# A change to a kernel

A Trainium2 kernel in raw Bass. Each change is traced through the code before it is run; then its result is given, and at the end why.

## The inputs

From the reference program:

~~~python
kernel_name = 'mk_perceiver_d1_seqx_r8_b17c1d'
~~~

The reference program's inputs, by name, type and shape:

~~~text
x: float32 [2, 128, 128]
ctx_1024: float32 [2, 2048, 128]
L0_xattn_Wq: float32 [128, 128]
L0_xattn_bq: float32 [128]
L0_xattn_Wk: float32 [128, 128]
L0_xattn_bk: float32 [128]
L0_xattn_Wv: float32 [128, 128]
L0_xattn_bv: float32 [128]
L0_xattn_Wo: float32 [128, 128]
L0_xattn_bo: float32 [128]
L0_attn_qkv_w: float32 [384, 128]
L0_attn_proj_w: float32 [128, 128]
L0_attn_proj_b: float32 [128]
L0_attn_slopes: float32 [16]
L0_ffn_keys: float32 [16, 128]
L0_ffn_w1: float32 [16, 512, 128]
L0_ffn_b1: float32 [16, 512]
L0_ffn_w2: float32 [16, 128, 512]
L0_ffn_b2: float32 [16, 128]
L0_ffn_rw: float32 [16, 128]
L0_ffn_rb: float32 [16]
~~~

## The kernel

This version passes the check below.

~~~python
import math
import numpy as np
import concourse.bass as bass
from concourse import mybir
from contextlib import ExitStack
B, S, D, H = 2, 128, 128, 16
DK = D // H
CTX = 2048
E, F, TOP = 16, 512, 4
FC = F // 128
NK = CTX // 128
PAIRS = H // 2
GH = 4
NG = H // GH
HALF = 64
M_ROWS = 3
TERM0 = 16
TERMS = [(0, 0), (0, 1), (0, 2), (1, 0), (1, 1), (2, 0)]
K_RUNS = [(0, 3), (3, 2), (5, 1)]
SCALE = DK ** -0.5
LN_EPS = 1e-5
CLIP = 1e-12
MAX_BIAS = 8.0
ONES2 = 0x3F803F80
def build(nc, x, ctxT, wq, wk, wv, wo, bqk, bv, bo, qkvw, projw, projb, slopes,
          keysT, w1, b1, w2, b2, rwT, rb, ident_in, blocks_in, rot_in, dist_in, tri_in, quart_in, sumrow_in, sel3_in, out):
    fp32, bf16, i32 = mybir.dt.float32, mybir.dt.bfloat16, mybir.dt.int32
    ALU, ACT, AX = mybir.AluOpType, mybir.ActivationFunctionType, mybir.AxisListType
    with ExitStack() as es:
        def sb(name, shape, dt=fp32):
            return es.enter_context(nc.sbuf_tensor(name, shape, dt))
        def sem(name):
            return es.enter_context(nc.semaphore(name))
        ident = sb("ident", [128, 128])
        identb = sb("identb", [128, 128], bf16)
        blocks = sb("blocks", [128, H])
        blocksb = sb("blocksb", [128, H], bf16)
        rot = sb("rot", [128, 2, DK])
        dist = sb("dist", [128, 128])
        tri = sb("tri", [128, E, E])
        quart = sb("quart", [128, GH])
        sumrow = sb("sumrow", [128, GH])
        xs = sb("xs", [128, B, D])
        cT = sb("cT", [128, B, CTX])
        wqs, wks, wvs, wos = (sb(n, [128, 128]) for n in ("wqs", "wks", "wvs", "wos"))
        qkvs = sb("qkvs", [128, 3 * D])
        projs = sb("projs", [128, D])
        cols = sb("cols", [128, 2])
        bvB, boB, pbB, slB = (sb(n, [128, w]) for n, w in (("bvB", D), ("boB", D), ("pbB", D), ("slB", H)))
        w1s = sb("w1s", [128, E * F])
        b1s = sb("b1s", [128, E * FC])
        b2s = sb("b2s", [E, D])
        keys_s, rw_s = sb("keys_s", [128, E]), sb("rw_s", [128, E])
        rb_s = sb("rb_s", [1, E])
        kst = sb("kst", [128, B, PAIRS, CTX], bf16)
        kf = sb("kf", [128, CTX])
        kr = sb("kr", [128, 2, 1024])
        kmx = sb("kmx", [128, B * H])
        vau = sb("vau", [128, B * NK, H, DK + 1])
        qst = sb("qst", [128, PAIRS, 2, B * S], bf16)
        qf = sb("qf", [128, B * S])
        qr = sb("qr", [128, B * S])
        qp = sb("qp", [128, len(TERMS), B * S], bf16)
        NE = 4
        ex = sb("ex", [128, NE, 512])
        mx2 = sb("mx2", [128, B, H, 2])
        mx = sb("mx", [128, B, H])
        ngm = sb("ngm", [128, GH])
        ngr = sb("ngr", [128, GH])
        mpad = sb("mpad", [128, 2, GH // 2, 128], bf16)
        oS = sb("oS", [128, B, 512])
        zero = sb("zero", [128, 8])
        expo = sb("expo", [128, 64])
        st = sb("st", [128, B, 6])
        mv = sb("mv", [128, B, 2])
        rstd = sb("rstd", [128, B])
        xn = sb("xn", [128, B, D])
        xT = sb("xT", [128, B * S])
        rec = sb("rec", [128, B, H])
        cn = sb("cn", [128, B, D])
        cnT = sb("cnT", [128, B * S])
        qsq = sb("qsq", [128, B * S])
        blbk = sb("blbk", [128, H])
        kmaxc = sb("kmaxc", [B * H, 1])
        kbc = sb("kbc", [B * H, 128])
        count = sb("count", [128, 1])
        fk = sb("fk", [128, 2, 128], bf16)
        fq = sb("fq", [128, 2, 2, 128], bf16)
        fv = sb("fv", [128, GH, DK + 1])
        fo = sb("fo", [128, 128])
        facc = sb("facc", [128, 128])
        sm = sb("sm", [128, B, H])
        sl8 = sb("sl8", [128, H])
        qT = sb("qT", [128, B, 128])
        neg = sb("neg", [128, 128])
        gk = sb("gk", [128, E])
        ksq2 = sb("ksq2", [128, E])
        lg = sb("lg", [128, B, E])
        lmx = sb("lmx", [128, B])
        rk = sb("rk", [128, B, E])
        wr = sb("wr", [128, B, E])
        wsum = sb("wsum", [128, B])
        wT = sb("wT", [E, B * S])
        sel3 = sb("sel3", [3 * E, E])
        sel3b = sb("sel3b", [3 * E, E], bf16)
        wr3 = sb("wr3", [128, B, 3, E], bf16)
        wrr = sb("wrr", [128, B, E])
        w3T = sb("w3T", [3 * E, B * S], bf16)
        nrm = sb("nrm", [128, B, H])
        qbk = sb("qbk", [128, B, H])
        sumq = sb("sumq", [128, B, H])
        low = sb("low", [128, B, H])
        bad = sb("bad", [128, 1])
        onec = sb("onec", [128, 128])
        flag = sb("flag", [1, 1], i32)
        parts_d = nc.dram_tensor("parts_d", [2 * B, 2, 3, DK * PAIRS, 1024], bf16).ap()
        qparts_d = nc.dram_tensor("qparts_d", [2, len(TERMS), DK * PAIRS, B * S], bf16).ap()
        kflat = kst[:].rearrange("p b r k -> p (b r k)").bitcast(fp32)
        w2s = kflat[:, 0:E * FC * D].rearrange("p (n d) -> p n d", d=D)
        sc = [kflat[:, 10240 + 2048 * i:12288 + 2048 * i].rearrange("p (h k) -> p h k", h=H) for i in range(B)]
        pT = [cT[:, b, :].rearrange("p (h k) -> p h k", h=H) for b in range(B)]
        cflat = cT[:].rearrange("p b k -> p (b k)")
        rope = [kflat[:, 8192 + 512 * n:8704 + 512 * n].rearrange("p (b n) -> p b n", b=B) for n in range(3)]
        rankw = [kflat[:, 10240 + 512 * n:10752 + 512 * n].rearrange("p (b e f) -> p b e f", b=B, e=E) for n in range(2)]
        kq = ex[:, 0:B, :].rearrange("p b (h k) -> p b h k", h=GH)
        xsq = qsq
        yT = kflat[:, 12288:12544]
        fe, fC = kr[:, 0, 0:512], kr[:, 0, 512:1024]
        kp = w1s[:, 0:6144].bitcast(bf16).rearrange("p (n t k) -> p n t k", n=2 * B, t=3)
        ksq = ex[:].rearrange("p n k -> p (n k)").bitcast(bf16).rearrange("p (n k) -> p n k", n=2 * NG)
        kfs = [kf[:], w1s[:, 6144:8192]]
        alibi = kf[:].rearrange("p (h k) -> p h k", h=H)
        hid = [cflat[:, 1024 * i:1024 * (i + 1)].rearrange("p (f t) -> p f t", f=FC) for i in range(4)]
        ps = es.enter_context(nc.psum_tensor("ps", [128, 8, 512], fp32))
        d_x, d_w, d_wq, d_wv, d_q, d_wt, d_w2, d_out, d_const, d_bl, d_bv = (sem("d_" + n) for n in (
            "x", "w", "wq", "wv", "q", "wt", "w2", "out", "const", "bl", "bv"))
        d_c = [sem(f"d_c{n}") for n in range(2 * B)]
        d_kb = [sem(f"d_kb{n}") for n in range(2 * B)]
        d_kd = [sem(f"d_kd{n}") for n in range(2 * B)]
        d_qd = sem("d_qd")
        d_fg, d_fc, d_fs = sem("d_fg"), sem("d_fc"), sem("d_fs")
        s = {n: sem("s_" + n) for n in (
            "dve", "pool", "act", "pe", "init", "rstd", "xn", "xT", "xTc", "q", "qf", "qparts", "kproj", "kfe", "kcast", "kr", "kparts",
            "ksq", "kn", "kmx", "v", "vau", "unitA", "redA", "mpad", "mT", "mrow", "scB", "exp", "pv",
            "blk", "kmxT", "ones", "v2", "zb", "va", "selb", "wp3", "w3c", "xe", "nrm", "redn", "lowa", "okc", "tab", "alibi", "qkv", "rope", "qkT", "qkTc", "s2", "sc2", "ex2", "pT", "pTd", "pTa",
            "pv2", "cn2", "gprep", "lgt", "lgs", "rex", "wts", "wTp", "wTc", "up", "gelu", "wb", "mul", "down", "y", "yc", "yt",
            "f_C", "f_Cc", "f_sc", "f_ex", "f_max", "f_pv", "f_add", "f_end", "f_clr",
            "oS", "oT", "bnd", "low", "cnt", "flag", "cn", "cnT", "cnTc", "o", "x1")}
        block = es.enter_context(nc.Block())
        def units():
            return [(8 * g + GH * f + j, g // NG, GH * (g % NG) + j, f)
                    for g in range(B * NG) for f in range(2) for j in range(GH)]
        UNITS = units()
        def turn_bank(g):
            return 7 if g <= NG else 6
        N_CONST = 17
        LEAD = 2
        LAG = 2
        kst_v = kst[:].rearrange("p b r k -> p (b r) k")
        vau_v = vau[:].rearrange("p c h d -> p (c h) d")
        oS_v = oS[:].rearrange("p b n -> p (b n)")
        def bad_rows(eng):
            eng.wait_ge(s["flag"], 1)
            return eng.value_load(flag[0:1, 0:1], min_val=0, max_val=128)
        def clip_moves(sp):
            with sp.If(bad_rows(sp)):
                with sp.Fori(0, B) as b:
                    with sp.Fori(0, NG) as n:
                        g = b * NG + n
                        for r in range(2):
                            sp.dma_start(fq[:, r], qst[:, bass.ds(2 * n + r, 1), :, bass.ds(b * S, S)]
                                         .rearrange("p r a n -> p (r a) n")).then_inc(d_fg, 16)
                        sp.dma_start(fo[:], oS_v[:, bass.ds(128 * g, 128)]).then_inc(d_fg, 16)
                        with sp.Fori(0, NK) as c:
                            it = g * NK + c
                            sp.wait_ge(s["f_pv"], it + 1)
                            sp.dma_start(fk[:], kst_v[:, bass.ds(2 * g, 2), bass.ds(128 * c, 128)]).then_inc(d_fc, 16)
                            sp.dma_start(fv[:], vau_v[:, bass.ds((b * NK + c) * H + n * GH, GH), :]).then_inc(d_fc, 16)
                        sp.wait_ge(s["f_add"], (g + 1) * NK)
                        sp.dma_start(oS_v[:, bass.ds(128 * g, 128)], facc[:]).then_inc(d_fs, 16)
                sp.wait_ge(d_fs, B * NG * 16)
                sp.wait_ge(s["f_end"], 1)
        @block.sync
        def _(sp):
            sp.dma_start(wks[:], wk).then_inc(d_w, 16)
            sp.dma_start(cT[:, 0, 0:1024], ctxT[0, :, 0:1024]).then_inc(d_c[0], 16)
            sp.dma_start(xs[:], x.rearrange("b s d -> s b d")).then_inc(d_x, 16)
            sp.dma_start(cols[:, 0:2], bqk).then_inc(d_w, 16)
            sp.dma_start(ident[:], ident_in).then_inc(d_x, 16)
            sp.dma_start(wqs[:], wq).then_inc(d_wq, 16)
            sp.dma_start(cT[:, 0, 1024:CTX], ctxT[0, :, 1024:CTX]).then_inc(d_c[1], 16)
            sp.dma_start(cT[:, 1, 0:1024], ctxT[1, :, 0:1024]).then_inc(d_c[2], 16)
            sp.dma_start(wvs[:], wv).then_inc(d_wv, 16)
            sp.dma_start(cT[:, 1, 1024:CTX], ctxT[1, :, 1024:CTX]).then_inc(d_c[3], 16)
            def parts_out(n):
                sp.wait_ge(s["kparts"], n + 1)
                for a in range(2):
                    sp.dma_start(parts_d[n, a].rearrange("t r n -> r t n"), kp[HALF * a:HALF * a + HALF, n]).then_inc(d_kd[n], 16)
            def stack(n):
                b, k0 = n // 2, 1024 * (n % 2)
                sp.wait_ge(s["ones"], n + 1)
                sp.wait_ge(d_kd[n], 32)
                for a in range(2):
                    for t0, m in K_RUNS:
                        r0 = HALF * a + TERM0 + DK * t0
                        sp.dma_start(kst[r0:r0 + DK * m, b, :, k0:k0 + 1024],
                                     parts_d[n, a, 0:m].rearrange("t (d p) n -> (t d) p n", d=DK)).then_inc(d_kb[n], 16)
            sp.wait_ge(s["qparts"], 1)
            for a in range(2):
                sp.dma_start(qparts_d[a].rearrange("t r n -> r t n"), qp[HALF * a:HALF * a + HALF]).then_inc(d_qd, 16)
            parts_out(0)
            sp.wait_ge(s["init"], 1)
            sp.wait_ge(d_qd, 32)
            for a in range(2):
                r0 = HALF * a + TERM0
                sp.dma_start(qst[r0:HALF * a + HALF, :, a, :],
                             qparts_d[a].rearrange("t (d p) n -> (t d) p n", d=DK)).then_inc(d_q, 16)
            for n in range(2 * B):
                if n + 1 < 2 * B:
                    parts_out(n + 1)
                stack(n)
            for n in range(2 * B):
                sp.wait_ge(d_kd[n], 32)
            for n in range(4):
                sp.dma_start(w1s[:, n * E * F // 4:(n + 1) * E * F // 4], w1[:, n * E * F // 4:(n + 1) * E * F // 4])\
                    .then_inc(d_wt, 16)
            clip_moves(sp)
            sp.wait_ge(s["scB"], B * NG * NK)
            for n in range(4):
                sp.dma_start(w2s[:, 16 * n:16 * n + 16, :], w2[:, 16 * n:16 * n + 16, :]).then_inc(d_w2, 16)
            sp.wait_ge(s["x1"], 1)
            sp.dma_start(out.rearrange("b s d -> s b d"), xs[:]).then_inc(d_out, 16)
            sp.wait_ge(d_out, 16)
        @block.gpsimd
        def _(pool):
            chain = [0]
            def link(ins):
                chain[0] += 1
                ins.then_inc(s["pool"], 1)
                pool.wait_ge(s["pool"], chain[0])
            def rstds(n):
                pool.wait_ge(s["rstd"], 2 * n + 1)
                pool.tensor_tensor(rstd[:], rstd[:], expo[:, 0:B], ALU.pow).then_inc(s["rstd"], 1)
            pool.dma_start(blocks[:], blocks_in).then_inc(d_bl, 16)
            pool.dma_start(bvB[:], bv.broadcast_to([128, D])).then_inc(d_bv, 16)
            def ones(n):
                pool.memset(kst[:, n // 2, :, 1024 * (n % 2):1024 * (n % 2) + 1024].bitcast(i32), ONES2).then_inc(s["ones"], 1)
            link(pool.memset(expo[:, 0:B], -0.5))
            link(pool.memset(expo[:, 32:64], 0.5))
            ones(0)
            rstds(0)
            for n in range(1, 2 * B):
                ones(n)
            link(pool.memset(onec[:], 1.0))
            link(pool.memset(mpad[:].bitcast(i32), 0))
            link(pool.memset(vau[:, :, :, DK:DK + 1], 1.0))
            pool.sem_inc(s["init"], 1)
            for n in range(B * NK // 4):
                if n == 0:
                    pool.wait_ge(d_bv, 16)
                pool.wait_ge(s["va"], n + 1)
                v4 = vau[:, 4 * n:4 * n + 4, :, 0:DK]
                pool.tensor_tensor(v4, v4, bvB[:].rearrange("p (h d) -> p h d", h=H).unsqueeze(1).broadcast_to([128, 4, H, DK]),
                                   ALU.add).then_inc(s["vau"], 1)
            pool.wait_ge(s["nrm"], 1)
            n32 = nrm[:].rearrange("p b h -> p (b h)")
            pool.tensor_tensor(n32, n32, expo[:, 32:64], ALU.pow).then_inc(s["nrm"], 1)
            for dst, src in ((wos[:], wo), (boB[:], bo.broadcast_to([128, D])), (qkvs[:], qkvw), (projs[:], projw),
                             (pbB[:], projb.broadcast_to([128, D])), (slB[:], slopes.broadcast_to([128, H])),
                             (rot[:], rot_in), (dist[:], dist_in), (tri[:], tri_in), (quart[:], quart_in), (sumrow[:], sumrow_in),
                             (b1s[:], b1), (b2s[:], b2), (keys_s[:], keysT), (rw_s[:], rwT), (rb_s[:], rb), (sel3[:], sel3_in)):
                pool.dma_start(dst, src).then_inc(d_const, 16)
            pool.wait_ge(d_const, 16 * N_CONST)
            link(pool.tensor_scalar(sl8[:], slB[:], MAX_BIAS, None, ALU.mult))
            pool.wait_ge(s["kparts"], 2 * B)
            link(pool.tensor_tensor(alibi, dist[:].unsqueeze(1).broadcast_to([128, H, 128]),
                                    sl8[:].unsqueeze(2).broadcast_to([128, H, 128]), ALU.mult))
            link(pool.memset(neg[:], -1.0))
            link(pool.tensor_scalar(gk[:], keys_s[:], 2.0, None, ALU.mult))
            link(pool.tensor_tensor(gk[:], gk[:], rw_s[:], ALU.add))
            link(pool.tensor_tensor(ksq2[:], keys_s[:], keys_s[:], ALU.mult))
            pool.sem_inc(s["tab"], 1)
            rstds(1)
            rstds(2)
        @block.vector
        def _(dve):
            chain = [0]
            def link(ins):
                chain[0] += 1
                ins.then_inc(s["dve"], 1)
                dve.wait_ge(s["dve"], chain[0])
            def layer_norm(n):
                for b in range(B):
                    last = dve.bn_stats(st[:, b, :], xs[:, b, :])
                link(last)
                for b in range(B):
                    last = dve.bn_aggr(mv[:, b, :], st[:, b, :])
                link(last)
                dve.tensor_scalar(rstd[:], mv[:, :, 1], LN_EPS, None, ALU.add).then_inc(s["rstd"], 1)
                dve.wait_ge(s["rstd"], 2 * n + 2)
                for b in range(B):
                    last = dve.tensor_scalar(xn[:, b, :], xs[:, b, :], mv[:, b, 0:1], rstd[:, b:b + 1],
                                             ALU.subtract, ALU.mult)
                last.then_inc(s["xn"], 1)
                dve.wait_ge(s["xT"], n + 1)
                dve.tensor_copy(xT[:], ps[:, 7, 0:B * S]).then_inc(s["xTc"], 1)
            dve.memset(qst[:].bitcast(i32), 0).then_inc(s["init"], 1)
            dve.wait_ge(d_x, 32)
            link(dve.tensor_copy(identb[:], ident[:]))
            layer_norm(0)
            dve.wait_ge(d_w, 16 * 2)
            dve.wait_ge(s["q"], 1)
            link(dve.tensor_scalar(qf[:], ps[:, 7, 0:B * S], cols[:, 0:1], None, ALU.add))
            link(dve.tensor_copy(qp[:, 0:3, :], qf[:].unsqueeze(1).broadcast_to([128, 3, B * S])))
            link(dve.tensor_tensor(qr[:], qf[:], qp[:, 0, :], ALU.subtract))
            link(dve.tensor_copy(qp[:, 3:5, :], qr[:].unsqueeze(1).broadcast_to([128, 2, B * S])))
            dve.tensor_tensor(qp[:, 5, :], qr[:], qp[:, 3, :], ALU.subtract).then_inc(s["qparts"], 1)
            dve.wait_ge(d_bl, 16)
            dve.tensor_copy(blocksb[:], blocks[:]).then_inc(s["blk"], 1)
            for n in range(2 * B):
                kn = kfs[n // 2][:, 1024 * (n % 2):1024 * (n % 2) + 1024]
                if n >= 2:
                    dve.wait_ge(s["kparts"], n - 1)
                dve.wait_ge(s["kfe"], 2 * (n + 1))
                link(dve.tensor_tensor(kr[:, n % 2], kn, kp[:, n, 0, :], ALU.subtract))
                link(dve.tensor_copy(kp[:, n, 1, :], kr[:, n % 2]))
                dve.tensor_tensor(kp[:, n, 2, :], kr[:, n % 2], kp[:, n, 1, :], ALU.subtract).then_inc(s["kparts"], 1)
            def norms_max():
                dve.wait_ge(s["kn"], 1)
                dve.tensor_reduce(out=kmx[:].rearrange("p (b h) -> p b h", b=B), in_=ps[:, 6, :].rearrange("p (b c h) -> p b h c", b=B, h=H),
                                  axis=AX.X, op=ALU.max).then_inc(s["kmx"], 1)
                dve.wait_ge(s["kmx"], 1)
                dve.memset(ps[:, 6, :], 0.0).then_inc(s["zb"], 1)
                dve.tensor_tensor(qsq[:], qf[:], qf[:], ALU.mult)
                dve.tensor_scalar(blbk[:], blocks[:], cols[:, 1:2], None, ALU.mult)
            def norms_over_all():
                dve.wait_ge(s["kmxT"], 1)
                link(dve.tensor_reduce(out=kmaxc[:], in_=ps[0:B * H, 7, 0:128], axis=AX.X, op=ALU.max))
                dve.tensor_scalar(kbc[:], kmaxc[:].broadcast_to([B * H, 128]), 1.02, None, ALU.mult).then_inc(s["bnd"], 1)
            def bound_terms():
                dve.wait_ge(s["bnd"], 2)
                bnd = [ps[:, 7, 256 + B * H * t:256 + B * H * (t + 1)].rearrange("p (b h) -> p b h", b=B) for t in range(3)]
                link(dve.tensor_copy(sumq[:], bnd[0]))
                link(dve.tensor_copy(qbk[:], bnd[2]))
                dve.tensor_tensor(nrm[:], sumq[:], bnd[1], ALU.mult).then_inc(s["nrm"], 1)
                dve.wait_ge(s["nrm"], 1)
                dve.memset(ps[:, 7, :], 0.0).then_inc(s["zb"], 1)
            def maxima(n):
                u, b, h, f = UNITS[n]
                dve.wait_ge(s["unitA"], u + 1)
                dve.tensor_reduce(out=mx2[:, b, h, f:f + 1],
                                  in_=ps[:, 2 * (u % 2):2 * (u % 2) + 2, :].rearrange("p a k -> p (a k)"),
                                  axis=AX.X, op=ALU.max).then_inc(s["redA"], 1)
                if u % 8 == 7:
                    g = u // 8
                    hs = slice(GH * (g % NG), GH * (g % NG) + GH)
                    dve.wait_ge(s["redA"], u + 1)
                    link(dve.tensor_tensor(mx[:, b, hs], mx2[:, b, hs, 0], mx2[:, b, hs, 1], ALU.max))
                    link(dve.tensor_scalar(ngm[:], mx[:, b, hs], -1.0, None, ALU.mult))
                    if g == 0:
                        dve.wait_ge(s["init"], 2)
                    m = mpad[:, g % 2].rearrange("p r (a c) -> p (r a) c", a=2)
                    link(dve.tensor_copy(m[:, :, 0], ngm[:]))
                    link(dve.tensor_tensor(ngr[:], ngm[:], m[:, :, 0], ALU.subtract))
                    link(dve.tensor_copy(m[:, :, 1], ngr[:]))
                    dve.tensor_tensor(m[:, :, 2], ngr[:], m[:, :, 1], ALU.subtract).then_inc(s["mpad"], 1)
            def rows(g):
                b, r = g // NG, 2 * (g % NG)
                dve.wait_ge(s["mT"], g + 1)
                for a in range(2):
                    last = dve.tensor_copy(
                        qst[HALF * a:HALF * a + M_ROWS, r:r + 2, a, b * S:(b + 1) * S],
                        ps[HALF * a:HALF * a + M_ROWS, turn_bank(g), 0:128].bitcast(bf16).rearrange("p (r n) -> p r n", r=2))
                last.then_inc(s["mrow"], 1)
            def normalise(b, bank, before):
                dve.wait_ge(s["oT"], before + b + 1)
                o = ps[:, bank, :].rearrange("p (n g c) -> p n g c", n=NG, g=GH)
                r4 = rec[:, b, :].rearrange("p (n g) -> p n g", n=NG)
                link(dve.reciprocal(r4, o[:, :, :, DK]))
                dve.tensor_tensor(cn[:, b, :].rearrange("p (n g d) -> p n g d", n=NG, g=GH), o[:, :, :, 0:DK],
                                  r4.unsqueeze(3).broadcast_to([128, NG, GH, DK]), ALU.mult).then_inc(s["cn"], 1)
            def sums(b):
                dve.wait_ge(s["pv"], NK * NG * (b + 1))
                dve.tensor_copy(oS[:, b, :], ps[:, 6 + b, :]).then_inc(s["oS"], 1)
            for n in range(len(UNITS)):
                maxima(n)
                if n == 2:
                    norms_max()
                if n == 4:
                    norms_over_all()
                if n == 6:
                    bound_terms()
                if n % 8 == 0 and n:
                    rows(n // 8 - 1)
                if n == 8 * NG + 8 + LEAD - 1:
                    sums(0)
            rows(B * NG - 1)
            sums(B - 1)
            dve.wait_ge(s["nrm"], 2)
            link(dve.tensor_tensor(low[:], qbk[:], nrm[:], ALU.subtract))
            link(dve.tensor_tensor(low[:], low[:], mx[:], ALU.subtract))
            dve.sem_inc(s["lowa"], 1)
            for b in range(B):
                dve.wait_ge(s["oT"], b + 1)
                link(dve.tensor_copy(sumq[:, b, :].rearrange("p (n g) -> p n g", n=NG),
                                     ps[:, 4 + b, :].rearrange("p (n g c) -> p n g c", n=NG, g=GH)[:, :, :, DK]))
            dve.wait_ge(s["okc"], 1)
            link(dve.scalar_tensor_tensor(out=qbk[:], in0=sumq[:], scalar=1.01 * CLIP, in1=nrm[:], op0=ALU.mult, op1=ALU.is_le))
            dve.tensor_reduce(out=count[:], in_=qbk[:].rearrange("p b h -> p (b h)"), axis=AX.X, op=ALU.min)\
                .then_inc(s["cnt"], 1)
            dve.wait_ge(s["cnt"], 2)
            dve.tensor_scalar(flag[:], ps[0:1, 7, 0:1], -1.0, 128.0, ALU.mult, ALU.add).then_inc(s["flag"], 1)
            with dve.If(bad_rows(dve)):
                dve.memset(facc[:], 0.0).then_inc(s["f_clr"], 1)
                with dve.Fori(0, B) as b:
                    with dve.Fori(0, NG) as n:
                        g = b * NG + n
                        dve.wait_ge(s["f_C"], g + 1)
                        dve.tensor_scalar(fC, ps[:, 2, :], CLIP, None, ALU.mult).then_inc(s["f_Cc"], 1)
                        with dve.Fori(0, NK) as c:
                            it = g * NK + c
                            dve.wait_ge(s["f_Cc"], g + 1)
                            dve.wait_ge(s["f_clr"], g + 1)
                            dve.wait_ge(s["f_ex"], it + 1)
                            dve.tensor_tensor(fe, fe, fC, ALU.max).then_inc(s["f_max"], 1)
                            dve.wait_ge(s["f_pv"], it + 2)
                            for j in range(GH):
                                q = slice(32 * j, 32 * j + DK + 1)
                                last = dve.tensor_tensor(facc[q, :], facc[q, :], ps[q, 1, 0:128], ALU.add)
                            last.then_inc(s["f_add"], 1)
                            dve.wait_ge(s["f_add"], it + 1)
                        dve.wait_ge(d_fs, (g + 1) * 16)
                        dve.memset(facc[:], 0.0).then_inc(s["f_clr"], 1)
                dve.wait_ge(s["f_end"], 1)
            for b in range(B):
                normalise(b, 4 + b, 0)
            dve.wait_ge(s["cnT"], 1)
            dve.tensor_copy(cnT[:], ps[:, 7, 0:B * S]).then_inc(s["cnTc"], 1)
            dve.wait_ge(s["o"], 1)
            dve.wait_ge(d_const, 16 * N_CONST)
            link(dve.tensor_tensor(xs[:], xs[:], boB[:].unsqueeze(1).broadcast_to([128, B, D]), ALU.add))
            link(dve.tensor_tensor(xs[:], xs[:], ps[:, 6, 0:B * D].rearrange("p (b d) -> p b d", b=B), ALU.add))
            layer_norm(1)
            for b in range(B):
                dve.wait_ge(s["qkv"], b + 1)
                qk = ps[:, 4 + b, 0:2 * D].rearrange("p (h a d) -> p h a d", h=2 * H, a=2)
                t, u, r = (rope[n][:, b, :].rearrange("p (h a d) -> p h a d", h=2 * H, a=2) for n in range(3))
                cs, sn = (rot[:, n, :].rearrange("p (a d) -> p a d", a=2) for n in range(2))
                h2 = [128, 2 * H, DK // 2]
                for a in range(2):
                    dve.tensor_tensor(t[:, :, a], qk[:, :, a], cs[:, a].unsqueeze(1).broadcast_to(h2), ALU.mult)
                    last = dve.tensor_tensor(u[:, :, a], qk[:, :, 1 - a], sn[:, a].unsqueeze(1).broadcast_to(h2), ALU.mult)
                link(last)
                dve.tensor_tensor(rope[2][:, b, :], rope[0][:, b, :], rope[1][:, b, :], ALU.add).then_inc(s["rope"], 1)
            for b in range(B):
                dve.wait_ge(s["qkT"], b + 1)
                dve.tensor_copy(qT[:, b, :], ps[:, 6 + b, 0:128])
                dve.tensor_tensor(kq[:, b], ps[:, 6 + b, 128:256].unsqueeze(1).broadcast_to([128, GH, 128]),
                                  quart[:].unsqueeze(2).broadcast_to([128, GH, 128]), ALU.mult).then_inc(s["qkTc"], 1)
            dve.wait_ge(s["tab"], 1)
            def weights_back(u):
                dve.wait_ge(s["pT"], u + 1)
                dve.tensor_copy(pT[u // NG][:, 4 * (u % NG):4 * (u % NG) + 4, :],
                                ps[:, u, :].rearrange("p (h k) -> p h k", h=4)).then_inc(s["pTd"], 1)
            for u in range(B * NG):
                b, hs = u // NG, slice(GH * (u % NG), GH * (u % NG) + GH)
                dve.wait_ge(s["s2"], u + 1)
                link(dve.scalar_tensor_tensor(out=sc[b][:, hs, :].rearrange("p h k -> p (h k)"), in0=ps[:, u, :], scalar=SCALE,
                                              in1=alibi[:, hs, :].rearrange("p h k -> p (h k)"), op0=ALU.mult, op1=ALU.add))
                link(dve.tensor_reduce(out=sm[:, b, hs], in_=sc[b][:, hs, :], axis=AX.X, op=ALU.max))
                dve.tensor_scalar(sm[:, b, hs], sm[:, b, hs], -1.0, None, ALU.mult).then_inc(s["sc2"], 1)
                if u >= 2 and u % 2 == 0:
                    weights_back(u - 2)
            weights_back(B * NG - 2)
            for b in range(B):
                dve.wait_ge(s["pv2"], b + 1)
                dve.tensor_copy(oS[:, b, :], ps[:, 4 * b, :]).then_inc(s["oS"], 1)
            for b in range(B):
                normalise(b, 4 * b + 1, B)
            dve.wait_ge(s["cnT"], 2)
            dve.tensor_copy(cnT[:], ps[:, 3, 0:B * S]).then_inc(s["cnTc"], 1)
            link(dve.tensor_tensor(xs[:], xs[:], pbB[:].unsqueeze(1).broadcast_to([128, B, D]), ALU.add))
            dve.wait_ge(s["o"], 2)
            link(dve.tensor_tensor(xs[:], xs[:], ps[:, 2, 0:B * D].rearrange("p (b d) -> p b d", b=B), ALU.add))
            layer_norm(2)
            dve.wait_ge(s["xTc"], 3)
            dve.tensor_tensor(xsq[:], xT[:], xT[:], ALU.mult).then_inc(s["lgs"], 1)
            dve.wait_ge(s["lgt"], 1)
            link(dve.tensor_copy(lg[:], ps[:, 7, 256:256 + B * E].rearrange("p (b e) -> p b e", b=B)))
            link(dve.tensor_reduce(out=lmx[:], in_=lg[:], axis=AX.X, op=ALU.max))
            dve.tensor_tensor(wr[:], lg[:], lmx[:].unsqueeze(2).broadcast_to([128, B, E]), ALU.subtract).then_inc(s["rex"], 1)
            gt, eq = rankw
            for b in range(B):
                f_ = lg[:, b].unsqueeze(1).broadcast_to([128, E, E])
                e_ = lg[:, b].unsqueeze(2).broadcast_to([128, E, E])
                dve.tensor_tensor(gt[:, b], f_, e_, ALU.is_gt)
                last = dve.tensor_tensor(eq[:, b], f_, e_, ALU.is_equal)
            link(last)
            for b in range(B):
                last = dve.tensor_tensor(eq[:, b], eq[:, b], tri[:], ALU.mult)
            link(last)
            link(dve.tensor_tensor(gt.rearrange("p b e f -> p (b e f)"), gt.rearrange("p b e f -> p (b e f)"),
                                   eq.rearrange("p b e f -> p (b e f)"), ALU.add))
            link(dve.tensor_reduce(out=rk[:], in_=gt, axis=AX.X, op=ALU.add))
            dve.wait_ge(s["rex"], 2)
            link(dve.scalar_tensor_tensor(out=wr[:], in0=rk[:], scalar=TOP - 0.5, in1=wr[:], op0=ALU.is_lt, op1=ALU.mult))
            link(dve.tensor_reduce(out=wsum[:], in_=wr[:], axis=AX.X, op=ALU.add))
            link(dve.reciprocal(wsum[:], wsum[:]))
            link(dve.tensor_tensor(wr[:], wr[:], wsum[:].unsqueeze(2).broadcast_to([128, B, E]), ALU.mult))
            link(dve.tensor_copy(wr3[:, :, 0, :], wr[:]))
            link(dve.tensor_tensor(wrr[:], wr[:], wr3[:, :, 0, :], ALU.subtract))
            link(dve.tensor_copy(wr3[:, :, 1, :], wrr[:]))
            dve.tensor_tensor(wr3[:, :, 2, :], wrr[:], wr3[:, :, 1, :], ALU.subtract).then_inc(s["wts"], 1)
            dve.wait_ge(s["wTp"], 1)
            dve.tensor_copy(w3T[:], ps[0:3 * E, 5, 0:B * S // 2].bitcast(bf16)).then_inc(s["wTc"], 1)
            dve.wait_ge(s["wTp"], 2)
            dve.tensor_copy(wT[:], ps[0:E, 7, 0:B * S]).then_inc(s["wTc"], 1)
            for e in range(E):
                dve.wait_ge(s["gelu"], FC * (e + 1))
                dve.wait_ge(s["wb"], e + 1)
                dve.tensor_tensor(hid[e % 4], hid[e % 4],
                                  ps[:, 4 + e % 2, 0:B * S].unsqueeze(1).broadcast_to([128, FC, B * S]), ALU.mult)\
                    .then_inc(s["mul"], 1)
            dve.wait_ge(s["y"], 1)
            dve.tensor_copy(yT, ps[:, 6, 0:B * S]).then_inc(s["yc"], 1)
            dve.wait_ge(s["yt"], 1)
            dve.tensor_tensor(xs[:], xs[:], ps[:, 7, 0:B * D].rearrange("p (b d) -> p b d", b=B), ALU.add).then_inc(s["x1"], 1)
        @block.scalar
        def _(act):
            act.wait_ge(s["pool"], 1)
            act.activation(zero[:, 0:B], expo[:, 0:B], ACT.Exp)
            act.wait_ge(d_w, 16 * 2)
            def k_piece(u):
                n = u // 2
                h = slice(512 * (u % 2), 512 * (u % 2) + 512)
                act.wait_ge(s["kproj"], u + 1)
                act.activation(kp[:, n, 0, h], ps[:, u % 4, :], ACT.Identity, bias=cols[:, 1:2])
                act.activation(kfs[n // 2][:, 512 * (u % 4):512 * (u % 4) + 512], ps[:, u % 4, :], ACT.Identity,
                               bias=cols[:, 1:2]).then_inc(s["kfe"], 1)
                act.activation(ksq[:, u, :], ps[:, u % 4, :], ACT.Square).then_inc(s["ksq"], 1)
            def v_piece(n):
                act.wait_ge(s["v"], n + 1)
                act.activation(vau[:, 4 * n:4 * n + 4, :, 0:DK], ps[:, 4 + n % 2, :].rearrange("p (c h d) -> p c h d", c=4, h=H),
                               ACT.Copy).then_inc(s["va"], 1)
            for n in range(B * NG + 4):
                if n < B * NG:
                    k_piece(n)
                if n >= 4:
                    v_piece(n - 4)
            for g in range(B * NG):
                for c in range(NK):
                    n = NK * g + c
                    act.wait_ge(s["scB"], n + 1)
                    if n >= NE:
                        act.wait_ge(s["pv"], n - NE + 1)
                    act.activation(ex[:, n % NE, :], ps[:, 4 + n % 2, :], ACT.Exp, scale=SCALE).then_inc(s["exp"], 1)
            act.wait_ge(s["lowa"], 1)
            act.activation(nrm[:], low[:], ACT.Exp, scale=SCALE).then_inc(s["okc"], 1)
            with act.If(bad_rows(act)):
                with act.Fori(0, B * NG * NK) as it:
                    act.wait_ge(s["f_sc"], it + 1)
                    act.activation(fe, ps[:, 0, :], ACT.Exp, scale=SCALE).then_inc(s["f_ex"], 1)
            act.wait_ge(d_const, 16 * N_CONST)
            act.activation(sel3b[:], sel3[:], ACT.Copy).then_inc(s["selb"], 1)
            for b in range(B):
                act.wait_ge(s["qkv"], b + 1)
                act.wait_ge(s["rope"], b + 1)
                act.activation(vau[:, b, :, 0:DK], ps[:, 4 + b, 2 * D:3 * D].rearrange("p (h d) -> p h d", h=H), ACT.Copy)\
                    .then_inc(s["v2"], 1)
            def weights_back(u):
                act.wait_ge(s["pT"], u + 1)
                act.activation(pT[u // NG][:, 4 * (u % NG):4 * (u % NG) + 4, :], ps[:, u, :].rearrange("p (h k) -> p h k", h=4),
                               ACT.Copy).then_inc(s["pTa"], 1)
            for u in range(B * NG):
                b = u // NG
                act.wait_ge(s["sc2"], u + 1)
                for h in range(GH * (u % NG), GH * (u % NG) + GH):
                    last = act.activation(sc[b][:, h, :], sc[b][:, h, :], ACT.Exp, bias=sm[:, b, h:h + 1])
                last.then_inc(s["ex2"], 1)
                if u >= 2 and u % 2 == 0:
                    weights_back(u - 1)
            weights_back(B * NG - 1)
            act.wait_ge(s["rex"], 1)
            act.activation(wr[:], wr[:], ACT.Exp).then_inc(s["rex"], 1)
            for e in range(E):
                if e >= 4:
                    act.wait_ge(s["down"], e - 3)
                for n in range(FC):
                    act.wait_ge(s["up"], 2 * e + n // 2 + 1)
                    act.activation(hid[e % 4][:, n, :], ps[:, (2 * e + n // 2) % 4, 256 * (n % 2):256 * (n % 2) + 256], ACT.Gelu,
                                   bias=b1s[:, FC * e + n:FC * e + n + 1]).then_inc(s["gelu"], 1)
        @block.tensor
        def _(pe):
            cTf = cT[:].rearrange("p b k -> p (b k)")
            def norms(u):
                pe.wait_ge(s["ksq"], u + 1)
                if u == 0:
                    pe.wait_ge(s["blk"], 1)
                for c in range(4):
                    c0 = H * (4 * u + c)
                    last = pe.matmul(ps[:, 6, c0:c0 + H], ksq[:, u, 128 * c:128 * c + 128], blocksb[:], start=True, stop=True)
                if u == B * NG - 1:
                    last.then_inc(s["kn"], 1)
            def norms_turned():
                pe.wait_ge(s["kmx"], 1)
                pe.transpose(ps[0:B * H, 7, 0:128], kmx[:], ident[:]).then_inc(s["kmxT"], 1)
            def bound():
                pe.wait_ge(s["bnd"], 1)
                pe.matmul(ps[:, 7, 256 + B * H:256 + 2 * B * H], kbc[:], ident[0:B * H, 0:B * H], start=True, stop=True)
                for b in range(B):
                    c0 = 256 + H * b
                    pe.matmul(ps[:, 7, c0:c0 + H], qsq[:, b * S:(b + 1) * S], blocks[:], start=True, stop=True)
                    c0 += 2 * B * H
                    last = pe.matmul(ps[:, 7, c0:c0 + H], qf[:, b * S:(b + 1) * S], blbk[:], start=True, stop=True)
                last.then_inc(s["bnd"], 1)
            def keys(u):
                pe.wait_ge(d_c[u // 2], 16)
                if u >= 4:
                    pe.wait_ge(s["ksq"], u - 3)
                pe.matmul(ps[:, u % 4, :], wks[:], cTf[:, 512 * u:512 * u + 512], start=True, stop=True)\
                    .then_inc(s["kproj"], 1)
            def vals(n):
                if n >= 2:
                    pe.wait_ge(s["va"], n - 1)
                pe.wait_ge(d_wv, 16)
                for j in range(4):
                    c = 4 * n + j
                    last = pe.matmul(ps[:, 4 + n % 2, 128 * j:128 * j + 128], cTf[:, 128 * c:128 * c + 128], wvs[:],
                                     start=True, stop=True)
                last.then_inc(s["v"], 1)
            pe.wait_ge(d_w, 16 * 2)
            keys(0)
            keys(1)
            pe.wait_ge(s["xn"], 1)
            for b in range(B):
                last = pe.transpose(ps[:, 7, b * S:(b + 1) * S], xn[:, b, :], ident[:])
            last.then_inc(s["xT"], 1)
            keys(2)
            pe.wait_ge(s["xTc"], 1)
            pe.wait_ge(d_wq, 16)
            pe.matmul(ps[:, 7, 0:B * S], wqs[:], xT[:], start=True, stop=True).then_inc(s["q"], 1)
            keys(3)
            for n in range(4):
                vals(n)
                keys(4 + n)
            def unit(n):
                u, b, h, f = UNITS[n]
                if u == 0:
                    pe.wait_ge(d_q, 32)
                    pe.wait_ge(s["ksq"], NG * B)
                if u % 32 in (0, GH):
                    pe.wait_ge(d_kb[2 * b + f], 32 * len(K_RUNS))
                if u >= 2:
                    pe.wait_ge(s["redA"], u - 1)
                for j in range(2):
                    k0 = 1024 * f + 512 * j
                    last = pe.matmul(ps[:, 2 * (u % 2) + j, :], qst[:, h // 2, h % 2, b * S:(b + 1) * S],
                                     kst[:, b, h // 2, k0:k0 + 512], start=True, stop=True)
                last.then_inc(s["unitA"], 1)
            def turn(g):
                pe.wait_ge(s["mpad"], g + 1)
                if g:
                    pe.wait_ge(s["mrow"], g)
                else:
                    pe.wait_ge(s["zb"], 2)
                if g == NG + 1:
                    pe.wait_ge(s["oS"], 1)
                for r in range(2):
                    last = pe.transpose(ps[:, turn_bank(g), 64 * r:64 * r + 64].bitcast(bf16), mpad[:, g % 2, r, :], identb[:])
                last.then_inc(s["mT"], 1)
            def scores(g, c):
                b, r = g // NG, 2 * (g % NG)
                n = NK * g + c
                if c == 0:
                    pe.wait_ge(s["mrow"], g + 1)
                if n == 0:
                    pe.wait_ge(s["va"], B * NK // 4)
                if n >= 2:
                    pe.wait_ge(s["exp"], n - 1)
                for j in range(2):
                    last = pe.matmul(ps[:, 4 + n % 2, 256 * j:256 * j + 256], kst[:, b, r + j, 128 * c:128 * c + 128],
                                     qst[:, r + j, :, b * S:(b + 1) * S], start=True, stop=True)
                last.then_inc(s["scB"], 1)
            def values(g, c):
                b, hg = g // NG, g % NG
                n = NK * g + c
                pe.wait_ge(s["exp"], n + 1)
                if g % NG == 0 and c % 4 == 0:
                    pe.wait_ge(s["vau"], NG * b + c // 4 + 1)
                if n == NK * NG:
                    pe.wait_ge(s["mrow"], NG + 1)
                for j in range(GH):
                    last = pe.matmul(ps[32 * j:32 * j + DK + 1, 6 + b, 128 * hg:128 * hg + 128],
                                     vau[:, NK * b + c, GH * hg + j, :], ex[:, n % NE, 128 * j:128 * j + 128],
                                     start=(c == 0), stop=(c == NK - 1), tile_position=(0, 32 * j))
                last.then_inc(s["pv"], 1)
            nu = 0
            def ahead(n):
                if n < len(UNITS):
                    unit(n)
                if n % 8 == 0 and n:
                    turn(n // 8 - 1)
            for nu in range(8 + LEAD):
                ahead(nu)
                if nu in (1, 2):
                    for u in range(NG * (nu - 1), NG * nu):
                        norms(u)
                if nu == 4:
                    norms_turned()
                if nu == 6:
                    bound()
                if 3 <= nu < 3 + NG:
                    vals(NG + nu - 3)
            nu = 8 + LEAD
            for g in range(B * NG):
                for c in range(NK):
                    scores(g, c)
                    if c % 2 == 0 and nu <= len(UNITS):
                        ahead(nu)
                        nu += 1
                    if NK * g + c >= LAG:
                        values(*divmod(NK * g + c - LAG, NK))
            for n in range(B * NG * NK - LAG, B * NG * NK):
                values(*divmod(n, NK))
            def turn_sums(b):
                for n in range(NG):
                    last = pe.transpose(ps[:, 4 + b, 128 * n:128 * n + 128], oS[:, b, 128 * n:128 * n + 128], ident[:])
                return last
            pe.wait_ge(s["exp"], B * NG * NK)
            for b in range(B):
                pe.wait_ge(s["oS"], b + 1)
                turn_sums(b).then_inc(s["oT"], 1)
            pe.wait_ge(s["cnt"], 1)
            pe.matmul(ps[0:1, 7, 0:1], count[:], onec[:, 0:1], start=True, stop=True).then_inc(s["cnt"], 1)
            with pe.If(bad_rows(pe)):
                pe.sem_inc(s["f_pv"], 1)
                with pe.Fori(0, B * NG) as g:
                    pe.wait_ge(d_fg, (g + 1) * 48)
                    for j in range(GH):
                        last = pe.matmul(ps[:, 2, 128 * j:128 * j + 128], sumrow[:, j:j + 1].broadcast_to([128, 128]), fo[:],
                                         start=True, stop=True)
                    last.then_inc(s["f_C"], 1)
                    with pe.Fori(0, NK) as c:
                        it = g * NK + c
                        pe.wait_ge(d_fc, (it + 1) * 32)
                        for j in range(2):
                            last = pe.matmul(ps[:, 0, 256 * j:256 * j + 256], fk[:, j, :], fq[:, j].rearrange("p a n -> p (a n)"), start=True, stop=True)
                        last.then_inc(s["f_sc"], 1)
                        pe.wait_ge(s["f_max"], it + 1)
                        for j in range(GH):
                            last = pe.matmul(ps[32 * j:32 * j + DK + 1, 1, 0:128], fv[:, j, :], fe[:, 128 * j:128 * j + 128],
                                             start=True, stop=True, tile_position=(0, 32 * j))
                        last.then_inc(s["f_pv"], 1)
                        pe.wait_ge(s["f_add"], it + 1)
                pe.wait_ge(d_fs, B * NG * 16)
                turn_sums(0)
                turn_sums(1).then_inc(s["f_end"], 1)
            pe.wait_ge(s["cn"], B)
            for b in range(B):
                last = pe.transpose(ps[:, 7, b * S:(b + 1) * S], cn[:, b, :], ident[:])
            last.then_inc(s["cnT"], 1)
            pe.wait_ge(s["cnTc"], 1)
            pe.wait_ge(d_const, 16 * N_CONST)
            for b in range(B):
                last = pe.matmul(ps[:, 6, D * b:D * b + D], cnT[:, b * S:(b + 1) * S], wos[:], start=True, stop=True)
            last.then_inc(s["o"], 1)
            def turn_norm(n):
                pe.wait_ge(s["xn"], n + 1)
                for b in range(B):
                    last = pe.transpose(ps[:, 7, b * S:(b + 1) * S], xn[:, b, :], ident[:])
                last.then_inc(s["xT"], 1)
                pe.wait_ge(s["xTc"], n + 1)
            turn_norm(1)
            for b in range(B):
                pe.matmul(ps[:, 4 + b, 0:3 * D], xT[:, b * S:(b + 1) * S], qkvs[:], start=True, stop=True).then_inc(s["qkv"], 1)
            for b in range(B):
                pe.wait_ge(s["rope"], b + 1)
                for a in range(2):
                    last = pe.transpose(ps[:, 6 + b, 128 * a:128 * a + 128], rope[2][:, b, 128 * a:128 * a + 128], ident[:])
                last.then_inc(s["qkT"], 1)
            for b in range(B):
                pe.wait_ge(s["qkTc"], B if b else 1)
                for n in range(NG):
                    r = slice(32 * n, 32 * n + 32)
                    if b == 1 and n == 0:
                        pe.wait_ge(s["v2"], B)
                    pe.matmul(ps[:, 4 * b + n, :], qT[r, b, :], kq[r, b].rearrange("p h k -> p (h k)"),
                              start=True, stop=True, tile_position=(32 * n, 0)).then_inc(s["s2"], 1)
            def attend(u):
                b, n = u // NG, u % NG
                if u % 2:
                    pe.wait_ge(s["pTa"], u // 2 + 1)
                else:
                    pe.wait_ge(s["pTd"], u // 2 + 1)
                if u == 0:
                    pe.wait_ge(s["v2"], B)
                for j in range(GH):
                    last = pe.matmul(ps[32 * j:32 * j + DK + 1, 4 * b, 128 * n:128 * n + 128], vau[:, b, GH * n + j, :],
                                     pT[b][:, GH * n + j, :], start=True, stop=True, tile_position=(0, 32 * j))
                if n == NG - 1:
                    last.then_inc(s["pv2"], 1)
            def turn_sums2(b):
                pe.wait_ge(s["oS"], B + b + 1)
                for n in range(NG):
                    last = pe.transpose(ps[:, 4 * b + 1, 128 * n:128 * n + 128], oS[:, b, 128 * n:128 * n + 128], ident[:])
                last.then_inc(s["oT"], 1)
            for u in range(B * NG):
                pe.wait_ge(s["ex2"], u + 1)
                for j in range(GH):
                    last = pe.transpose(ps[:, u, 128 * j:128 * j + 128], sc[u // NG][:, GH * (u % NG) + j, :], ident[:])
                last.then_inc(s["pT"], 1)
                if u >= 2:
                    attend(u - 2)
            attend(B * NG - 2)
            attend(B * NG - 1)
            turn_sums2(0)
            turn_sums2(1)
            pe.wait_ge(s["cn"], 2 * B)
            for b in range(B):
                last = pe.transpose(ps[:, 3, b * S:(b + 1) * S], cn[:, b, :], ident[:])
            last.then_inc(s["cnT"], 1)
            pe.wait_ge(s["cnTc"], 2)
            for b in range(B):
                last = pe.matmul(ps[:, 2, D * b:D * b + D], cnT[:, b * S:(b + 1) * S], projs[:], start=True, stop=True)
            last.then_inc(s["o"], 1)
            turn_norm(2)
            pe.wait_ge(s["tab"], 1)
            pe.wait_ge(s["selb"], 1)
            def up(e):
                if e >= 2:
                    pe.wait_ge(s["gelu"], FC * (e - 1))
                pe.wait_ge(d_wt, 16 * 4)
                for n in range(FC):
                    f0 = F * e + 128 * n
                    last = pe.matmul(ps[:, (2 * e + n // 2) % 4, 256 * (n % 2):256 * (n % 2) + 256], w1s[:, f0:f0 + 128], xT[:],
                                     start=True, stop=True)
                    if n % 2:
                        last.then_inc(s["up"], 1)
            def weights(e):
                if e >= 2:
                    pe.wait_ge(s["mul"], e - 1)
                if e == 1:
                    pe.wait_ge(s["wTc"], 2)
                pe.matmul(ps[:, 4 + e % 2, 0:B * S], sel3b[:, e:e + 1].broadcast_to([3 * E, 128]), w3T[:], start=True, stop=True)\
                    .then_inc(s["wb"], 1)
            def down(e):
                pe.wait_ge(s["mul"], e + 1)
                for n in range(FC):
                    last = pe.matmul(ps[:, 6, 0:B * S], w2s[:, FC * e + n, :], hid[e % 4][:, n, :],
                                     start=(e == 0 and n == 0), stop=False)
                last.then_inc(s["down"], 1)
            up(0)
            pe.wait_ge(s["lgs"], 1)
            for b in range(B):
                o = ps[:, 7, 256 + E * b:256 + E * (b + 1)]
                pe.matmul(o, xsq[:, b * S:(b + 1) * S], neg[:, 0:E], start=True, stop=False)
                pe.matmul(o, neg[:], ksq2[:], start=False, stop=False)
                pe.matmul(o, xT[:, b * S:(b + 1) * S], gk[:], start=False, stop=False)
                last = pe.matmul(o, onec[0:1, :], rb_s[:], start=False, stop=True)
            last.then_inc(s["lgt"], 1)
            up(1)
            pe.wait_ge(s["wts"], 1)
            for b in range(B):
                last = pe.transpose(ps[0:3 * E, 5, b * S // 2:(b + 1) * S // 2].bitcast(bf16),
                                    wr3[:, b].rearrange("p t e -> p (t e)"), identb[:])
            last.then_inc(s["wTp"], 1)
            for b in range(B):
                last = pe.transpose(ps[0:E, 7, b * S:(b + 1) * S], wr[:, b, :], ident[:])
            last.then_inc(s["wTp"], 1)
            pe.wait_ge(s["wTc"], 1)
            weights(0)
            pe.wait_ge(d_w2, 16 * 4)
            for e in range(E):
                if e + 1 < E:
                    weights(e + 1)
                if e + 2 < E:
                    up(e + 2)
                down(e)
            pe.matmul(ps[:, 6, 0:B * S], b2s[:], wT[:], start=False, stop=True).then_inc(s["y"], 1)
            pe.wait_ge(s["yc"], 1)
            for b in range(B):
                last = pe.transpose(ps[:, 7, D * b:D * b + D], yT[:, b * S:(b + 1) * S], ident[:])
            last.then_inc(s["yt"], 1)
ROWS = np.arange(D).reshape(PAIRS, 2, DK).transpose(1, 2, 0).reshape(D)
def shape_tables():
    ident = np.eye(128, dtype=np.float32)
    blocks = np.eye(H, dtype=np.float32)[ROWS // DK]
    inv = (np.float32(1.0) / np.float32(10000.0) ** (np.arange(0, DK, 2, dtype=np.float32) / np.float32(DK)))
    freqs = np.arange(S, dtype=np.float32)[:, None] * inv[None, :].astype(np.float32)
    sin, cos = np.sin(freqs), np.cos(freqs)
    rot = np.stack([np.concatenate([cos, cos], 1), np.concatenate([-sin, sin], 1)], 1).astype(np.float32)
    pos = np.arange(S, dtype=np.float32)
    dist = np.minimum(pos[None, :] - pos[:, None], 0).astype(np.float32)
    tri = np.broadcast_to(np.tril(np.ones((E, E), np.float32), -1)[None], (128, E, E)).copy()
    quart = np.tile(np.repeat(np.eye(GH, dtype=np.float32), DK, axis=0), (NG, 1))
    sumrow = np.zeros((128, GH), np.float32)
    sumrow[32 * np.arange(GH) + DK, np.arange(GH)] = 1
    return {"ident": ident, "blocks": blocks, "rot": rot, "dist": dist, "tri": tri, "quart": quart, "sumrow": sumrow, "sel3": np.tile(np.eye(E, dtype=np.float32), (3, 1)),}
def kernel(**inputs):
    import numpy as _np
    import concourse.bacc as _bacc
    from concourse import mybir as _mybir
    from concourse.bass_utils import run_bass_kernel_spmd as _run
    i = {k: _np.asarray(v) for k, v in inputs.items()}
    p = "L0_xattn_"
    arrays = {
        "x": i["x"],
        "ctxT": i["ctx_1024"].transpose(0, 2, 1),
        "wq": i[p + "Wq"][ROWS].T, "wk": i[p + "Wk"][ROWS].T, "wv": i[p + "Wv"].T, "wo": i[p + "Wo"].T,
        "bqk": _np.stack([i[p + "bq"][ROWS], i[p + "bk"][ROWS]], axis=1), "bv": i[p + "bv"][None], "bo": i[p + "bo"][None],
        "qkvw": i["L0_attn_qkv_w"].T, "projw": i["L0_attn_proj_w"].T, "projb": i["L0_attn_proj_b"][None],
        "slopes": i["L0_attn_slopes"][None],
        "keysT": i["L0_ffn_keys"].T,
        "w1": i["L0_ffn_w1"].transpose(2, 0, 1).reshape(D, E * F),
        "b1": i["L0_ffn_b1"].reshape(E * FC, 128).T,
        "w2": i["L0_ffn_w2"].reshape(E, D, FC, 128).transpose(3, 0, 2, 1).reshape(128, E * FC, D),
        "b2": i["L0_ffn_b2"], "rwT": i["L0_ffn_rw"].T, "rb": i["L0_ffn_rb"][None],
        **shape_tables(),
    }
    nc = _bacc.Bacc("TRN2", target_bir_lowering=False, num_devices=1)
    feed, args = {}, []
    for name, a in arrays.items():
        feed["in_" + name] = _np.ascontiguousarray(a)
        args.append(nc.dram_tensor("in_" + name, a.shape, _mybir.dt.from_np(a.dtype), kind="ExternalInput").ap())
    args.append(nc.dram_tensor("out_x", (B, S, D), _mybir.dt.float32, kind="ExternalOutput").ap())
    build(nc, *args)
    return _run(nc, [feed], core_ids=[0]).results[0]["out_x"]
~~~

## The check

Each version is built for the chip and then run in the instruction-level simulator with its race detector on. The run must end, and the outputs must be finite and agree with the reference within bounds. A version can fail by a data race, a semaphore race, a deadlock, NaN or inf, wrong values, a read of memory that it has not written, or a refusal by the build. The simulator fills memory that was never written with NaN and refuses most reads of bytes that still belong to an earlier tile.

## Change 1, to the kernel above

~~~diff
--- before.py
+++ after.py
@@ -19,7 +19,7 @@
 K_RUNS = [(0, 3), (3, 2), (5, 1)]
 SCALE = DK ** -0.5
 LN_EPS = 1e-5
-CLIP = 1e-12
+CLIP = 1e-4
 MAX_BIAS = 8.0
 ONES2 = 0x3F803F80
 def build(nc, x, ctxT, wq, wk, wv, wo, bqk, bv, bo, qkvw, projw, projb, slopes,
~~~

### Trace

1. One hunk: `CLIP = 1e-12` becomes `CLIP = 1e-4`. It feeds `scalar=1.01 * CLIP` in the test that fills `qbk`, hence `count`, `flag` and the branches under `bad_rows`. It also feeds `dve.tensor_scalar(fC, ps[:, 2, :], CLIP, ...)`, which is reached only inside the branch. No shape, bank or semaphore is renamed.

2. Both uses are fp32 immediates, and 1e-4 is as legal as 1e-12. The branch bodies are built either way, so the build sees no new instruction. The build closes at once.

3. When is the branch taken? `nrm` holds exp(SCALE * (q·bk − 1.02·|q|·kmax − mx)), a lower bound on exp(score − max). `sumq` holds the sum of exponentials over 2048 keys. The row is good if 1.01 * CLIP * sumq <= nrm. For near-uniform attention, sumq approaches 2048. The old threshold is then about 2.07e-9, an exponent near −20. The new one is about 0.207, an exponent near −1.57. One failing head in one token makes `count` 0 on that partition, and `flag` = 128 − the sum of `count` becomes at least 1.

4. Does the data cross −1.57? With SCALE 0.354 and DK 8, projections of unit variance give |q| near 3 and kmax near 5, so the exponent is several units below zero and sumq falls only to some hundreds. The branch is then taken. With projections of standard deviation near 0.2, the exponent stays near −1 and the branch is skipped. `setup_inputs` is not printed, so this is probable, not certain.

5. Does the branch terminate? PE adds 1 to `f_pv`; SP waits `it + 1` and issues two copies on `d_fc`. At it=0 PE waits 32, raises `f_sc` to 1, ACT raises `f_ex` to 1, DVE raises `f_max` to 1, PE raises `f_pv` to 2, DVE waits `it + 2` = 2 and raises `f_add` to 1. At it=15 `f_add` is 16; SP waits (0+1)*16, copies `facc`, `d_fs` is 16, and DVE clears `facc` with `f_clr` 2. The next g waits `f_clr` 2. At it=127 `f_pv` is 129 and `f_add` 128; `d_fs` ends at 128, as PE awaits. Three copies per g give `d_fg` 48 per g. No deadlock.

6. Are `fe`, `fk`, `fv`, `fq` and the banks ordered? ACT rewrites `fe` after `f_sc`, which PE issues after `f_add` of the preceding trip, hence after its value matmuls. SP reloads `fk`, `fv` after `f_pv`. `fq` and `fo` are reloaded after `f_add` reaches 16(g+1). Bank 0 is read before `f_ex`, bank 1 before `f_add`, bank 2 before `f_Cc`, each ahead of the next PE write. These close.

7. Who writes the constants of the branch? PE reads `sumrow[:, j:j + 1].broadcast_to([128, 128])` at g=0, j=0. `sumrow` comes from `pool.dma_start(dst, src).then_inc(d_const, 16)`, among the 17 copies. PE's first `pe.wait_ge(d_const, 16 * N_CONST)` stands after the branch, following `cnTc`.

8. Could another engine carry that order? Pool raises `nrm` to 2 before issuing those copies, so DVE's `wait_ge(s["nrm"], 2)` does not cover them. DVE waits on `d_const` only after `s["o"]`, ACT only after its branch, and SP not at all. `cnt`, `flag` and `d_fg` therefore do not imply `d_const`. Pool's `tab` is awaited far later. The Trainium skill's DMA page states that completion is known only from the full semaphore increment. The question stays open and becomes a finding: once the branch is taken, the write of `sumrow` and PE's read have no order between them. While the branch was skipped, that read never ran.

9. Values: lifting weights to 1e-4 of the sum touches only a minor share of keys; `facc` row DK also sums the lifted weights, so `normalise` divides by them. The shift is likely small beside the residual, though expert ranking can flip near ties. If the branch is skipped, the result is unchanged.

10. Weighing: if the threshold trips, the unordered `sumrow` access is met at the first trip of the branch, ahead of any value comparison. If it does not trip, the version passes unchanged. Unit-scale projections make tripping somewhat the likelier case, so the forecast is a data race, with a pass as the main rival and wrong values third.

Verdict before the run: it fails with a data race (chance of passing: 36 in 100).

### Result

The version failed with a data race.

~~~text
RaceCondition: Single-core race (core 0)
READ(sumrow) without proper synchronization with prior op WRITE(sumrow) that updates d_const to 176, but this READ only waited on d_const >= 0. The prior op is SDMA packets on SWDGE queue 0 (qPoolDynamic) engines 0,1,2,3,4,5,6,7,8,9,10,11,12,13,14,15 (#12 on engine 0).
Prior Instruction I-294 :  PL DMACopy out=[dt.float32@sumrow_set:[[4, 128], [1, 4]]] in=[dt.float32@in_sumrow_set:[[4, 128], [1, 4]]] queue=qPoolDynamic mode=Copy oob_is_err=True cce_op=AluOpType.bypass single_packet=False ant_dge_precooked=False  update:S[d_const]+=16
Current Instruction I-3048 :  PE Matmult wait:S[d_fg]>=R[PE_tmp_3045] out=[dt.float32@ps_set+1024:[[4096, 128], [1, 128]]] in=[dt.float32@fo_set:[[128, 128], [1, 128]], dt.float32@sumrow_set:[[4, 128], [0, 128]]] start_tensor_calc=True stop_tensor_calc=True tile_size=(128, 128) tile_position=(0, 0) 
~~~

## Trying a fix

Steps 7 and 8 found this fault: I-294 is Pool's copy into `sumrow`, the eleventh on `d_const` (176), and I-3048 is PE's matmul, waiting only on `d_fg`. The repair makes PE wait on `d_const` for all 17 copies, 272, because partial counts of that shared semaphore identify no single copy.

~~~diff
--- before.py
+++ after.py
@@ -735,4 +735,5 @@
             with pe.If(bad_rows(pe)):
                 pe.sem_inc(s["f_pv"], 1)
+                pe.wait_ge(d_const, 16 * N_CONST)
                 with pe.Fori(0, B * NG) as g:
                     pe.wait_ge(d_fg, (g + 1) * 48)
~~~

The wait precedes every `sumrow` read in the branch. Pool issues the 17 copies without needing the branch, so 272 arrives and no deadlock follows; the later PE wait is already met. The other semaphores of the branch close by count. The remaining risk is wrong values: a floor of 1e-4 over 2048 keys may add up to 0.2 of the mass before renormalising, though the conservative test may trip where few weights are that small. A pass is more likely than not. Chance of passing: 66 in 100.

The patched version passed the check.

The run confirms the cure with `CLIP` still at 1e-4: the race is gone, the branch completes and the values stay within bounds; the patched version was not run on a chip. The wait also covers 16 copies that this matmul does not read, so it gives up their overlap with PE's work in the branch. A semaphore for `sumrow` alone would be narrower. No part of the change is lost.

## Why change 1 failed

The deciding rule comes from the race message and the Trainium skill's DMA page: data has landed only when the full increment has arrived. Before the change the same unguarded read stood in the kernel, protected only because the branch was skipped at 1e-12. A chip is exposed too, since nothing holds PE back from stale `sumrow`; whether the copy would in practice be late is not run.

The trace in hindsight. The forecast was right. Steps 7 and 8 decided it.

Step 3 is false in "1.02·|q|·kmax": 1.02 multiplies the squared key norm, and Pool takes the power 0.5 of the product, so the factor is √1.02, about 1.01. The thresholds 2.07e-9 and 0.207 recount correctly, and the conclusion stands.

Step 4 rested on a guess about the unprinted inputs. Its "near −1" for projections of standard deviation near 0.2 is too far from zero: scaling its own |q| and kmax by 0.2 each gives a product of 0.6, so the bound and the maximum together lower the exponent by at most about 0.43. Its conclusion that the branch would be skipped in that case stands. The reported read inside the branch settles that it is taken.

Step 9 guessed that the value shift is small. The patched version keeps `CLIP` at 1e-4 and agrees with the reference within bounds, so the shift is tolerable for these inputs; its size is not printed.

To carry over. When a changed constant can switch on a runtime branch that was skipped before, check that each DMA-loaded operand read inside that branch is ordered after the full completion count of its load, by a wait on the reading engine or through another engine that has waited for it.
